# A change to a kernel

A Trainium2 kernel in raw Bass. Each change is traced through the code before it is run; then its result is given, and at the end why.

## The inputs

The reference program's inputs, by name, type and shape:

~~~text
x: float32 [128, 32, 512]
itok_B_78_3631: int32 [128]
itok_B_0_15: int32 [128]
itok_B_2_6: int32 [128]
L0_cond_log_dt: float32 [32]
L0_cond_C: float32 [32, 64, 2]
L0_cond_log_A_real: float32 [32, 64]
L0_cond_A_imag: float32 [32, 64]
L0_cond_D: float32 [32]
L1_cond_weights: float32 [16, 32, 32]
L2_cond_weights: float32 [16, 32, 32]
L3_cond_W_gate: float32 [1376, 512]
L3_cond_W_up: float32 [1376, 512]
L3_cond_W_down: float32 [512, 1376]
L3_cond_A_gate: float32 [1, 16, 16, 512]
L3_cond_B_gate: float32 [1, 16, 1376, 16]
L3_cond_A_up: float32 [1, 16, 16, 512]
L3_cond_B_up: float32 [1, 16, 1376, 16]
L3_cond_A_down: float32 [1, 16, 16, 1376]
L3_cond_B_down: float32 [1, 16, 512, 16]
~~~

## The kernel

This version passes the check below. Parts that the changes do not touch are left out, as marked.

~~~python
import math
from contextlib import ExitStack
import concourse.bass as bass
from concourse import mybir
ALU = mybir.AluOpType
ACT = mybir.ActivationFunctionType
F32 = mybir.dt.float32
F32R = mybir.dt.float32r
I32 = mybir.dt.int32
SP, ACTE = mybir.EngineType.SP, mybir.EngineType.Activation
B, C, T = 128, 32, 512
NS = 64
NCOND = 16
F = 1376
NA, RANK = 16, 16
P = 128
KT = T // P
FT = -(-F // P)
FTAIL = F - (FT - 1) * P
FP = FT * P
UI, UN = 32, T // 32
GB = P // C
NG = 2
BB = NG * GB
TB = BB * C
NBLK = B // BB
WGU = 2 * KT * FP
TN = GB * C
NT = B // GB
PAIRS = ((8, 11), (0, 4), (4, 8))
FW = {q: min(b * P, F) - a * P for q, (a, b) in enumerate(PAIRS)}
NAG = 2 * GB * RANK
KW = 2 * F + NAG
OFF_U = F + NAG
NAD = GB * RANK
DW = NAD + T + NAD
DH = (NAD + T) // 2
WA, WAD, WB, WBD = RANK * 2 * KT, RANK * FT, FT * 2 * P, T
WDJ = ((0, 4), (4, 8), (8, 11))
NW = 2 * KT + len(WDJ)
ROUND = 12582912.0
PIC = 3.1415925
# ... lines 43 to 46 left out
K_ID, K_BLK = 0, 128
K_N = 384
K_T, K_PU, K_PV, K_S = 0, 512, 528, 560
K_PN = 568
NTP = 4
NUW = 6
NWE, NUE = 6, 10
NW_KF, NW_T, NW_MLP = 4, 40, 30
UCOLS, VCOLS = C * UN, C * UI
X_SB = UCOLS
X_SBH = UCOLS + C
X_V = UCOLS + 2 * C
X_COS = X_V + VCOLS
X_CB = X_COS + UCOLS
X_N = X_CB + C
def cond_resid_kernel(nc, xT, x, lens, idx, ssm, dskip, cst, cstp, w1t, w2, wall, ta, tad, tb, tbd, out):
    kpad = nc.dram_tensor("kpad", (C, P + T), F32, kind="Internal").ap()
    x1p = nc.dram_tensor("x1p", (B * C, T), F32, kind="Internal").ap()
    tm_d = nc.dram_tensor("tm_d", (NCOND, C, 2, C), F32, kind="Internal").ap()
    x1p_bct = x1p.rearrange("(b c) t -> b c t", c=C)
    ctx = ExitStack()
    with ctx:
        def sem(name):
            return ctx.enter_context(nc.semaphore(name))
        def sbin(stack):
            return lambda name, shape, dt=F32: stack.enter_context(nc.sbuf_tensor(name, shape, dt))
        ps = ctx.enter_context(nc.psum_tensor("ps", [P, 8, 512], F32))
        gub = [ps[:, n, :] for n in range(4)]
        atp = ps[:, 4, :]
# ... lines 76 to 80 left out
        def split_buffers(name, shape):
            hi = sbin(ctx)(name + "_hi", shape, F32R)
            with ExitStack() as raw_only:
                raw = sbin(raw_only)(name + "_raw", shape)
            return hi, raw, sbin(ctx)(name + "_lo", shape, F32R)
        sb = sbin(ctx)
# ... lines 87 to 103 left out
        sb = sbin(ctx)
        mk = sb("mk", [P, T])
        prep = ExitStack()
        sb = sbin(prep)
# ... lines 108 to 111 left out
        sb = sbin(ctx)
# ... lines 113 to 121 left out
        sb = sbin(prep)
# ... lines 123 to 134 left out
        sb = sbin(conv)
# ... lines 136 to 139 left out
        sb = sbin(ctx)
        brs.append(sb("braw1", [P, 4 * 2 * P]))
        bst = sb("bst", [P, 2, 4 * 2 * P], F32R)
        bdst = sb("bdst", [P, T], F32R)
        x3n = sb("x3n", [P, 2, T])
        x3s = [sb("x3_hi", [P, KT, TN], F32R), sb("x3_lo", [P, KT, TN], F32R)]
        x3m = sb("x3m", [P, T])
        act_t = sb("act_t", [P, T])
        ats = [sb("at_hi", [P, T], F32R), sb("at_lo", [P, T], F32R)]
        tm = sb("tm", [P, 2, P])
        ts2 = [sb("t_hi", [P, 2, P], F32R), sb("t_lo", [P, 2, P], F32R)]
        tr2 = sb("tr2", [P, 2, P])
        tdm = sb("tdm", [P, P])
        tdr = sb("tdr", [P, P])
        tds = [sb("td_hi", [P, P], F32R), sb("td_lo", [P, P], F32R)]
        outb = sb("outb", [P, T])
        names = """pk cst cstp small lens w12 zer kf kout wm wms tst tt0 tt1 tt2 tt3 x0
            a1 da dch ph tg kuv kps whi wlo wlv y
            ev yst0 yst1 wz msk
            xin xsum x1hi x1lo wbd x3mm x3n x3t x3hi x3lo
            ag aghi aglo ad adhi adlo b0 b1 bhi blo bd bdhi bdlo
            bfree la tm tmt thi2 tlo2 x3k gu silu mul att atv dn ahi alo td tdm tdt tdhi tdlo accd evac ost""".split() + [
            f"wl{n}" for n in range(NW)] + [f"u{q}" for q in range(C // 2)]
        s = {n: sem("s_" + n) for n in names}
        def at(eng, value):
            return value if isinstance(value, int) else eng.snap(value)
        ident = cs[:, K_ID:K_ID + P]
        tvals = csp[:, K_T:K_T + T]
        def u_pair(q):
            return (ub[:, q] if q < NUW else ua[:, q - NUW] if q < 2 * NUW else ux[:, q - 2 * NUW])
        def load_toeplitz(eng, q):
            src = kpad[2 * q:2 * q + 2, 0:T]
            src = bass.AP(src.tensor, src.offset, [[1, P], [P + T, 2], [1, T]])
            eng.dma_start(tr[:, q % NTP], src).then_inc(s[f"tt{q % NTP}"], 16)
        def load_u(eng, q):
            eng.dma_start(u_pair(q), xT[2 * q:2 * q + 2].rearrange("c p w -> p c w")).then_inc(s[f"u{q}"], 16)
        def entries(engine, i, which, count, lo, hi):
            row = ixs[0:1, bass.ds((i * 2 + which) * BB + lo, hi - lo)]
            _, values = nc.values_load_multi_w_load_instructions(row, engines=(engine,), min_val=0, max_val=count - 1)
            return [bass.ds(v, 1) for v in values]
        pu = csp[:, K_PU:K_PU + UN]
        pv = csp[:, K_PV:K_PV + UI]
        def outer(eng, dst, col, powers, n):
            return eng.tensor_tensor(dst.rearrange("p (h n) -> p h n", n=n),
                                     sm[:, col, :].unsqueeze(2).to_broadcast([P, C, n]),
                                     powers.unsqueeze(1).to_broadcast([P, C, n]), ALU.mult)
        def at_end(n):
            return x3s[n][:].rearrange("p k n -> p (k n)")
        def w_part(gate_up, down, n):
            if n < 2 * KT:
                u, k = n // KT, n % KT
                return gate_up[:, k, u * OFF_U:u * OFF_U + F]
            j0, j1 = WDJ[n - 2 * KT]
            return down[:, j0:j1, NAD:NAD + T]
        def w_hbm(n):
            if n < 2 * KT:
                return wall[:, n * FP:n * FP + F]
            j0, j1 = WDJ[n - 2 * KT]
            return wall[:, WGU + j0 * T:WGU + j1 * T].rearrange("p (j t) -> p j t", t=T)
        def ad_slot(tile, p):
            o = (NAD + T) * p
            return tile[:, :, o:o + NAD]
        def ag_view(tile, u):
            o = F + u * NAD
            return tile[:, :, o:o + NAD].rearrange("p k (b r) -> p k b r", r=RANK)
        def ag_from(u):
            return agraw[:].rearrange("p (b r u k) -> p u k b r", b=GB, u=2, k=KT)[:, u]
        def ad_view(tile, p):
            return ad_slot(tile, p).rearrange("p j (b r) -> p j b r", r=RANK)
        def ad_from():
            return adraw[:].rearrange("p (b r j) -> p j b r", b=GB, j=FT)
        def b_view(p, q):
            n = PAIRS[q][1] - PAIRS[q][0]
            return bst[:, (p + q) % 2, 0:n * 2 * P].rearrange("p (u j f) -> p j u f", u=2, f=P)
        def b_from(p, q):
            n = PAIRS[q][1] - PAIRS[q][0]
            return brs[(p + q) % 2][:, 0:n * 2 * P].rearrange("p (j u f) -> p j u f", u=2, f=P)
        block = ctx.enter_context(nc.Block())
        @block.sync
        def _(sp):
# ... lines 220 to 227 left out
            def load_w(n):
                sp.dma_start(w_part(wg_raw, wd_raw, n), w_hbm(n)).then_inc(s[f"wl{n}"], 16)
# ... lines 230 to 236 left out
            def load_wbd(t, e, p):
                if t is not None:
                    sp.wait_ge(s["x3mm"], t)
                for b in range(GB):
                    p0, p1 = b * C, (b + 1) * C
                    sp.dma_start(wbd[p0:p1, p, :, p0:p1].bitcast(F32), tm_d[e[b]].rearrange("a c l d -> (a c) l d")
                                 ).then_inc(s["wbd"], 16)
            def load_x(t):
                row = at(sp, t * TN)
                sp.wait_ge(s["x3mm"], t)
                sp.dma_start(xa[:], x1p[bass.ds(row, TN), :]).then_inc(s["xin"], 16)
                sp.dma_start(xb[:], x[bass.ds(row, TN), :]).then_inc(s["xin"], 16)
            def load_ag(t, e, first=False):
                if not first:
                    sp.wait_ge(s["aglo"], t)
                for b in range(GB):
                    sp.dma_start(agraw[:, b * WA:(b + 1) * WA], ta[e[b]].rearrange("a p w -> (a p) w")
                                 ).then_inc(s["ag"], 16)
            def load_ad(t, e, first=False):
                if not first:
                    sp.wait_ge(s["adlo"], t)
                for b in range(GB):
                    sp.dma_start(adraw[:, b * WAD:(b + 1) * WAD], tad[e[b]].rearrange("a p w -> (a p) w")
                                 ).then_inc(s["ad"], 16)
            def load_b(t, e, p, q, free=None):
                if free is not None:
                    sp.wait_ge(s["blo"], free)
                    sp.sem_inc(s["bfree"], 1)
                o, w = PAIRS[q][0] * 2 * P, (PAIRS[q][1] - PAIRS[q][0]) * 2 * P
                for b in range(GB):
                    rows = tb[e[b], :, o:o + w].rearrange("a k w -> (a k) w")
                    sp.dma_start(brs[(p + q) % 2][b * 2 * RANK:(b + 1) * 2 * RANK, 0:w],
                                 rows.unsqueeze(1).to_broadcast([RANK, 2, w])).then_inc(s[f"b{(p + q) % 2}"], 16)
            def load_bd(t, e, first=False):
                if not first:
                    sp.wait_ge(s["bdlo"], t)
                for b in range(GB):
                    rows = tbd[e[b]].rearrange("a k w -> (a k) w")
                    sp.dma_start(bdraw[b * 2 * RANK:(b + 1) * 2 * RANK, :],
                                 rows.unsqueeze(1).to_broadcast([RANK, 2, T])).then_inc(s["bd"], 16)
            def store_out(t):
                row = at(sp, t * TN)
                sp.wait_ge(s["evac"], t + 1)
                sp.dma_start(out[bass.ds(row, TN), :], outb[:]).then_inc(s["ost"], 16)
            def mix_data(t, e, p):
                load_x(t)
                load_wbd(t - 1, e, p)
            def tile_io(t, p, here, there, mixes, first=False, last=False):
                if not last:
                    load_ag(t + 1, there)
                    load_ad(t + 1, there)
                load_b(t, here, p, 2, t * 3 + 1)
                if not last:
                    load_b(t + 1, there, 1 - p, 0, t * 3 + 2)
                if mixes is not None:
                    mix_data(t + 2, mixes, p)
                if not first:
                    store_out(t - 1)
                if not last:
                    load_b(t + 1, there, 1 - p, 1, t * 3 + 3)
                    load_bd(t + 1, there)
            def block_io(i, first=False, last=False):
                here = entries(SP, i, 0, NA, 0, BB)
                there = None if last else entries(SP, i + 1, 0, NA, 0, GB)
                mixes = None if last else entries(SP, i + 1, 1, NCOND, 0, BB)
                if first:
                    load_b(0, here[0:GB], 0, 1)
                tile_io(i * 2, 0, here[0:GB], here[GB:], None if last else mixes[0:GB], first=first)
                tile_io(i * 2 + 1, 1, here[GB:], there, None if last else mixes[GB:], last=last)
            sp.wait_ge(s["kout"], 32)
            for q in range(NTP):
                load_toeplitz(sp, q)
            sp.wait_ge(s["small"], 32)
            sp.wait_ge(s["wz"], 1)
            sp.wait_ge(s["tst"], 16)
# ... lines 312 to 334 left out
            def to_tile(c):
                sp.dma_start(xa[c:P:C, :], yo[0:GB, c // 2 % 2, c % 2, :]).then_inc(s["x0"], 16)
            def store_y(q):
                sp.dma_start(x1p_bct[:, 2 * q:2 * q + 2, :], yo[:, q % 2]).then_inc(s[f"yst{q % 2}"], 16)
# ... lines 339 to 359 left out
            sp.wait_ge(s["yst1"], 16 * C // 4)
            load_x(1)
            block_io(0, first=True)
            with sp.Fori(1, NBLK - 1) as i:
                block_io(i)
            block_io(NBLK - 1, last=True)
            for n, cols in enumerate((slice(0, DH), slice(DH, T))):
                sp.wait_ge(s["evac"], NT + n)
                sp.dma_start(out[(NT - 1) * TN:NT * TN, cols], outb[:, cols]).then_inc(s["ost"], 16)
            sp.wait_ge(s["ost"], 16 * (NT + 1))
        @block.gpsimd
        def _(pool):
            nc.gpsimd.memset(zer[:], 0.0).then_inc(s["zer"], 1)
            nc.gpsimd.memset(wbd[:].bitcast(F32), 0.0).then_inc(s["wz"], 1)
            def w_low(n):
                pool.wait_ge(s["whi"], n + 1)
                nc.gpsimd.tensor_tensor(w_part(wg_lo, wd_lo, n), w_part(wg_raw, wd_raw, n),
                                        w_part(wg_hi, wd_hi, n).bitcast(F32), ALU.subtract).then_inc(s["wlo"], 1)
            pool.wait_ge(s["kf"], 1)
            for n in (0, 1, 2, 3, 4, 5, 8, 9, 10):
                w_low(n)
            sub = nc.gpsimd.tensor_tensor
            def x_sum(t):
                pool.wait_ge(s["xin"], t * 32)
                sub(xa[:], xa[:], xb[:], ALU.add).then_inc(s["xsum"], 1)
            def x1_low(t):
                pool.wait_ge(s["x1hi"], t + 1)
                sub(x1_lo[:], xa[:], x1_hi[:].bitcast(F32), ALU.subtract).then_inc(s["x1lo"], 1)
            def ag_low(t):
                pool.wait_ge(s["aghi"], t + 1)
                for u in range(2):
                    last = sub(ag_view(wg_lo, u), ag_from(u), ag_view(wg_hi, u).bitcast(F32), ALU.subtract)
                last.then_inc(s["aglo"], 1)
            def ad_low(t, p):
                pool.wait_ge(s["adhi"], t + 1)
                sub(ad_view(wd_lo, p), ad_from(), ad_view(wd_hi, p).bitcast(F32), ALU.subtract).then_inc(s["adlo"], 1)
            def b_low(t, p, q):
                pool.wait_ge(s["bhi"], t * 3 + q + 1)
                v = b_view(p, q)
                sub(v, b_from(p, q), v.bitcast(F32), ALU.subtract).then_inc(s["blo"], 1)
            def bd_low(t):
                pool.wait_ge(s["bdhi"], t + 1)
                sub(bdst[:], bdraw[:], bdst[:].bitcast(F32), ALU.subtract).then_inc(s["bdlo"], 1)
            ag_low(0)
            ad_low(0, 0)
            b_low(0, 0, 0)
            def tile_lows(t, p, last=False):
                if not last:
                    x_sum(t + 1)
                    x1_low(t + 1)
                b_low(t, p, 1)
                if not last:
                    ag_low(t + 1)
                b_low(t, p, 2)
                bd_low(t)
                if not last:
                    ad_low(t + 1, 1 - p)
                    b_low(t + 1, 1 - p, 0)
            with pool.Fori(0, NBLK - 1) as i:
                tile_lows(i * 2, 0)
                tile_lows(i * 2 + 1, 1)
            tile_lows(NT - 2, 0)
            tile_lows(NT - 1, 1, last=True)
        @block.scalar
        def _(act):
            def w_high(chunks):
                for n in chunks:
                    act.wait_ge(s[f"wl{n}"], 16)
                    nc.scalar.activation(w_part(wg_hi, wd_hi, n), w_part(wg_raw, wd_raw, n), ACT.Copy
                                         ).then_inc(s["whi"], 1)
# ... lines 430 to 444 left out
            wm3 = wmp.rearrange("c (s d) -> c s d", d=C)
            nc.scalar.activation(wms[:, :, 0, :].bitcast(F32R), wm3, ACT.Copy).then_inc(s["wms"], 1)
            w_high(range(1, NWE))
            act.wait_ge(s["kf"], 1)
# ... lines 449 to 452 left out
            copy = nc.scalar.activation
            def x1_high(t):
                act.wait_ge(s["xsum"], t + 1)
                copy(x1_hi[:], xa[:], ACT.Copy).then_inc(s["x1hi"], 1)
            def x3_copy(t):
                act.wait_ge(s["x3mm"], t + 1)
                copy(x3m[:], misc, ACT.Copy).then_inc(s["x3n"], 1)
            def x3_keep(t, p, free=None):
                act.wait_ge(s["x3n"], t + 1)
                if free is not None:
                    act.wait_ge(s["evac"], free)
                copy(x3n[:, p, :], x3m[:], ACT.Copy).then_inc(s["x3k"], 1)
            def x3_high(t, free=None):
                act.wait_ge(s["x3t"], t + 1)
                if free is not None:
                    act.wait_ge(s["gu"], free)
                copy(x3s[0][:].rearrange("p k n -> p (k n)"), misc, ACT.Copy).then_inc(s["x3hi"], 1)
            def ag_high(t, first=False):
                act.wait_ge(s["ag"], (t + 1) * 16 * GB)
                if not first:
                    act.wait_ge(s["la"], t)
                for u in range(2):
                    last = copy(ag_view(wg_hi, u), ag_from(u), ACT.Copy)
                last.then_inc(s["aghi"], 1)
            def ad_high(t, p, free=None):
                act.wait_ge(s["ad"], (t + 1) * 16 * GB)
                if free is not None:
                    act.wait_ge(s["td"], free)
                copy(ad_view(wd_hi, p), ad_from(), ACT.Copy).then_inc(s["adhi"], 1)
            def b_high(t, p, q, free=None):
                slot = (p + q) % 2
                act.wait_ge(s[f"b{slot}"], (t * 3 + q - slot) * 8 * GB + 16 * GB)
                if free is not None:
                    act.wait_ge(s["gu"], free)
                copy(b_view(p, q), b_from(p, q), ACT.Copy, scale=odd[:, 0:1]).then_inc(s["bhi"], 1)
            def bd_high(t, first=False):
                act.wait_ge(s["bd"], (t + 1) * 16 * GB)
                if not first:
                    act.wait_ge(s["accd"], t)
                copy(bdst[:], bdraw[:], ACT.Copy, scale=odd[:, 0:1]).then_inc(s["bdhi"], 1)
            def silu(t, p, q):
                w = FW[q]
                act.wait_ge(s["gu"], t * 3 + q + 1)
                copy(act_t[:, 0:w], gub[2 * ((p + q) % 2)][:, 0:w], ACT.Silu).then_inc(s["silu"], 1)
            def a_high(t, q, to=None):
                n = PAIRS[q][1] - PAIRS[q][0]
                if q == 0:
                    act.wait_ge(s["att"], t + 1)
                elif to is not None:
                    act.wait_ge(s["att"], NT + 1)
                else:
                    act.wait_ge(s["dn"], t * 2 + q)
                    act.wait_ge(s["atv"], t * 2 + q)
                copy((ats[0] if to is None else to)[:, 0:n * P], atp[:, 0:n * P], ACT.Copy).then_inc(s["ahi"], 1)
            def t_high(t):
                act.wait_ge(s["tmt"], t + 1)
                copy(ts2[0][:], tr2[:], ACT.Copy).then_inc(s["thi2"], 1)
            def td_high(t):
                act.wait_ge(s["tdt"], t + 1)
                copy(tds[0][:], tdr[:], ACT.Copy).then_inc(s["tdhi"], 1)
            ag_high(0, True)
            ad_high(0, 0)
# ... lines 515 to 518 left out
            act.wait_ge(s["yst0"], 16 * C // 4)
            act.wait_ge(s["yst1"], 16 * C // 4)
            b_high(0, 0, 0)
            x3_copy(0)
            x3_high(0)
            x3_keep(0, 0)
            def tile_act(t, p, first=False, last=False):
                if not first:
                    silu(t - 1, 1 - p, 2)
                if not last:
                    x1_high(t + 1)
                if not first:
                    a_high(t - 1, 2)
                t_high(t)
                if not last:
                    x3_copy(t + 1)
                b_high(t, p, 1, None if first else t * 3)
                silu(t, p, 0)
                if not last:
                    ag_high(t + 1)
                a_high(t, 0)
                if not first:
                    td_high(t - 1)
                b_high(t, p, 2, t * 3 + 1)
                silu(t, p, 1)
                bd_high(t, first)
                if not last:
                    x3_keep(t + 1, 1 - p, None if first else t)
                    ad_high(t + 1, 1 - p, None if first else t)
                    b_high(t + 1, 1 - p, 0, t * 3 + 2)
                a_high(t, 1)
                if not last:
                    x3_high(t + 1, t * 3 + 3)
            tile_act(0, 0, first=True)
            tile_act(1, 1)
            with act.Fori(1, NBLK - 1) as i:
                tile_act(i * 2, 0)
                tile_act(i * 2 + 1, 1)
            tile_act(NT - 2, 0)
            tile_act(NT - 1, 1, last=True)
            silu(NT - 1, 1, 2)
            a_high(NT - 1, 2, at_end(0))
            td_high(NT - 1)
        @block.vector
        def _(dve):
            chain = [0]
            def link(ins):
                chain[0] += 1
                ins.then_inc(s["dch"], 1)
                dve.wait_ge(s["dch"], chain[0])
            V = nc.vector
            def w_low(n):
                dve.wait_ge(s["whi"], n + 1)
                V.tensor_tensor(w_part(wg_lo, wd_lo, n), w_part(wg_raw, wd_raw, n),
                                w_part(wg_hi, wd_hi, n).bitcast(F32), ALU.subtract).then_inc(s["wlv"], 1)
            def v(n):
                return sm[:, n, :]
            DT, EA, A_, BI, TH = 0, 1, 2, 3, 4
# ... lines 577 to 622 left out
            def pair(n):
                return sm[:, n:n + 2, :]
            def twice(a):
                return a.unsqueeze(1).to_broadcast([P, 2, C])
# ... lines 627 to 667 left out
            V.tensor_tensor(wms[:, :, 1, :].bitcast(F32R), wmp.rearrange("c (s d) -> c s d", d=C),
                            wms[:, :, 0, :], ALU.subtract).then_inc(s["wms"], 1)
            for n in range(2):
                dve.wait_ge(s["kps"], n + 1)
                last = V.tensor_scalar(kf[:].rearrange("i h j -> i (h j)")[:, n * 512:(n + 1) * 512], kp[n], 2.0,
                                       None, ALU.mult)
            link(last)
            dve.wait_ge(s["small"], 32)
            d0 = kf[0:1, :, 0:1].rearrange("i h j -> i (h j)")
            V.tensor_tensor(d0, d0, dsk[:], ALU.add).then_inc(s["kf"], 1)
            link(V.tensor_scalar(atp[:, 2 * P:3 * P], ident, 0.0, None, ALU.mult))
            link(V.tensor_reduce(odd[:], ident.rearrange("p (n e) -> p n e", e=2)[:, :, 1:2], mybir.AxisListType.XY, ALU.add))
            link(V.tensor_reduce(mask4[:], ident.rearrange("p (b e) -> p b e", b=GB), mybir.AxisListType.X, ALU.add))
            V.tensor_scalar(mask[:].rearrange("p (b r) -> p b r", b=GB), mask4[:].unsqueeze(2).to_broadcast([P, GB, RANK]),
                            0.5, None, ALU.mult).then_inc(s["msk"], 1)
            dve.wait_ge(s["msk"], 1)
            for h in range(C):
# ... lines 685 to 692 left out
            def x3_low(t):
                dve.wait_ge(s["x3hi"], t + 1)
                tt(x3s[1][:].rearrange("p k n -> p (k n)"), misc, x3s[0][:].rearrange("p k n -> p (k n)").bitcast(F32),
                   ALU.subtract).then_inc(s["x3lo"], 1)
            def turn(to, of, blocks):
                for i, j in blocks:
                    rows, cols = slice(i * C, (i + 1) * C), slice(j * C, (j + 1) * C)
                    last = V.transpose(to[cols].rearrange("f (k n) -> f k n", n=P)[:, :, rows],
                                       of[rows].rearrange("n (k f) -> n k f", f=P)[:, :, cols])
                return last
            GRID = [(i, j) for i in range(GB) for j in range(GB)]
            def x3_turn(t, part, done=False):
                dve.wait_ge(s["x3n"], t + 1)
                last = turn(misc, x3m[:], part)
                if done:
                    last.then_inc(s["x3t"], 1)
            def a_turn(t, q):
                dve.wait_ge(s["mul"], t * 3 + q + 1)
                turn(atp, act_t[:], GRID).then_inc(s["atv"], 1)
            def t_mask(t, p):
                dve.wait_ge(s["la"], t + 1)
                dup = [2, NAD, 2]
                tt(tm[:].rearrange("p u (n e) -> p u n e", e=2),
                   gub[2 * (p % 2)][:, FW[0]:FW[0] + NAG].rearrange("p (u n) -> p u n", u=2).unsqueeze(3).to_broadcast([P] + dup),
                   mask[:].unsqueeze(1).unsqueeze(3).to_broadcast([P] + dup), ALU.mult).then_inc(s["tm"], 1)
            def t_turn(t):
                dve.wait_ge(s["tm"], t + 1)
                V.transpose(tr2[:].rearrange("p u n -> p (u n)"), tm[:].rearrange("p u n -> p (u n)")
                            ).then_inc(s["tmt"], 1)
            def td_turn(t):
                dve.wait_ge(s["tdm"], t + 1)
                V.transpose(tdr[:], tdm[:]).then_inc(s["tdt"], 1)
            def t_low(t):
                dve.wait_ge(s["thi2"], t + 1)
                tt(ts2[1][:], tr2[:], ts2[0][:].bitcast(F32), ALU.subtract).then_inc(s["tlo2"], 1)
            def act_mul(t, p, q):
                w = FW[q]
                dve.wait_ge(s["silu"], t * 3 + q + 1)
                tt(act_t[:, 0:w], act_t[:, 0:w], gub[2 * ((p + q) % 2) + 1][:, 0:w], ALU.mult).then_inc(s["mul"], 1)
            def a_low(t, q, to=None):
                n = PAIRS[q][1] - PAIRS[q][0]
                hi, lo = to or ats
                dve.wait_ge(s["ahi"], t * 3 + q + 1)
                tt(lo[:, 0:n * P], atp[:, 0:n * P], hi[:, 0:n * P].bitcast(F32), ALU.subtract
                   ).then_inc(s["alo"], 1)
            def td_mask(t, p):
                dve.wait_ge(s["td"], t + 1)
                cols = acc[0][:, 0:NAD] if p == 0 else acc[1][:, DH - NAD:DH]
                dup = [NAD, 2]
                tt(tdm[:].rearrange("p (n e) -> p n e", e=2), cols.unsqueeze(2).to_broadcast([P] + dup),
                   mask[:].unsqueeze(2).to_broadcast([P] + dup), ALU.mult).then_inc(s["tdm"], 1)
            def td_low(t):
                dve.wait_ge(s["tdhi"], t + 1)
                tt(tds[1][:], tdr[:], tds[0][:].bitcast(F32), ALU.subtract).then_inc(s["tdlo"], 1)
            def out_sum(t, p, stored=None):
                dve.wait_ge(s["accd"], t + 1)
                dve.wait_ge(s["x3k"], t + 1)
                if stored is not None:
                    dve.wait_ge(s["ost"], stored)
                cut = DH - NAD if p == 0 else DH
                left = acc[0][:, NAD:DH] if p == 0 else acc[0]
                right = acc[1] if p == 0 else acc[1][:, 0:DH - NAD]
                tt(outb[:, 0:cut], left, x3n[:, p, 0:cut], ALU.add)
                tt(outb[:, cut:T], right, x3n[:, p, cut:T], ALU.add).then_inc(s["evac"], 1)
            dve.wait_ge(s["x0"], 16 * (5 + GB))
            tt(xa[:], xa[:], xb[:], ALU.add).then_inc(s["xsum"], 1)
            dve.wait_ge(s["x1hi"], 1)
            tt(x1_lo[:], xa[:], x1_hi[:].bitcast(F32), ALU.subtract).then_inc(s["x1lo"], 1)
            x3_low(0)
            def tile_dve(t, p, first=False, second=False, last=False):
                if not first:
                    act_mul(t - 1, 1 - p, 2)
                    a_turn(t - 1, 2)
                t_mask(t, p)
                t_turn(t)
                if not first:
                    a_low(t - 1, 2)
                t_low(t)
                if not last:
                    x3_turn(t + 1, GRID[0:8])
                act_mul(t, p, 0)
                if not last:
                    x3_turn(t + 1, GRID[8:16], True)
                if not first:
                    td_mask(t - 1, 1 - p)
                    td_turn(t - 1)
                a_low(t, 0)
                if not first:
                    td_low(t - 1)
                    out_sum(t - 1, 1 - p, None if second else (t - 1) * 16)
                act_mul(t, p, 1)
                a_turn(t, 1)
                a_low(t, 1)
                if not last:
                    x3_low(t + 1)
            tile_dve(0, 0, first=True)
            tile_dve(1, 1, second=True)
            with dve.Fori(1, NBLK - 1) as i:
                tile_dve(i * 2, 0)
                tile_dve(i * 2 + 1, 1)
            tile_dve(NT - 2, 0)
            tile_dve(NT - 1, 1, last=True)
            act_mul(NT - 1, 1, 2)
            a_low(NT - 1, 2, (at_end(0), at_end(1)))
            td_mask(NT - 1, 1)
            td_turn(NT - 1)
            td_low(NT - 1)
            dve.wait_ge(s["x3k"], NT)
            dve.wait_ge(s["ost"], (NT - 1) * 16)
            for n, (bank, cols) in enumerate(((acc[0], slice(0, DH)), (acc[1][:, 0:DH - NAD], slice(DH, T)))):
                dve.wait_ge(s["accd"], NT + n)
                tt(outb[:, cols], bank, x3n[:, 1, cols], ALU.add).then_inc(s["evac"], 1)
        @block.tensor
        def _(pe):
# ... lines 807 to 824 left out
            PASSES = ((0, 0), (0, 1), (1, 0))
            def keep_warm(bank, n):
                for _ in range(n):
                    mm(bank[:, 0:2 * P], wg_hi[:, 0, 0:P], wg_hi[:, 0, 0:2 * P], start=True, stop=True)
# ... lines 829 to 846 left out
            def mix(t, p):
                pe.wait_ge(s["x1hi"], t + 1)
                pe.wait_ge(s["wbd"], (t + 1) * 16 * GB)
                mm(misc, wbd[:, p, 0, :], x1_hi[:], start=True, stop=False)
                mm(misc, wbd[:, p, 1, :], x1_hi[:], start=False, stop=False)
                pe.wait_ge(s["x1lo"], t + 1)
                mm(misc, wbd[:, p, 0, :], x1_lo[:], start=False, stop=True).then_inc(s["x3mm"], 1)
            def chunk(p, q, u):
                bank = gub[2 * ((p + q) % 2) + u]
                w = FW[q]
                o = u * OFF_U + PAIRS[q][0] * P
                n = w + NAG if (q == 0 and u == 0) else w
                for k in range(KT):
                    for a, b in PASSES:
                        last = mm(bank[:, 0:n], x3s[a][:, k, :], wgs[b][:, k, o:o + n],
                                  start=(k == 0 and a + b == 0), stop=False, skip_group_check=True)
                return last
            def lora_b(t, p, q):
                pe.wait_ge(s["blo"], t * 3 + q + 1)
                w = FW[q]
                n = (PAIRS[q][1] - PAIRS[q][0]) * P
                for u in range(2):
                    for a in range(2):
                        last = mm(gub[2 * ((p + q) % 2) + u][:, 0:w], ts2[a][:, u, :],
                                  bst[:, (p + q) % 2, u * n:u * n + w], start=False, stop=(a == 1),
                                  skip_group_check=True)
                last.then_inc(s["gu"], 1)
            def a_turn(t, q):
                pe.wait_ge(s["mul"], t * 3 + q + 1)
                j0, j1 = PAIRS[q]
                for j in range(j0, j1):
                    m = P if j < FT - 1 else FTAIL
                    o = (j - j0) * P
                    last = nc.tensor.transpose(atp[0:m, o:o + P], act_t[:, o:o + m], ident)
                last.then_inc(s["att"], 1)
            def down(t, p, q, blocks=None):
                pe.wait_ge(s["alo"], t * 3 + q + 1)
                j0, j1 = PAIRS[q]
                for j in range(j0, j1) if blocks is None else blocks:
                    m = P if j < FT - 1 else FTAIL
                    for a, b in PASSES:
                        for h in range(2):
                            o = NAD * p + h * DH
                            last = mm(acc[h], ats[a][0:m, (j - j0) * P:(j - j0 + 1) * P], wds[b][0:m, j, o:o + DH],
                                      start=(q == 0 and j == j0 and a + b == 0), stop=False, skip_group_check=True)
                if blocks is None:
                    last.then_inc(s["td" if q == 2 else "dn"], 1)
            def down_half(h, blocks):
                j0 = PAIRS[2][0]
                o = NAD + h * DH
                for j in blocks:
                    for a, b in PASSES:
                        last = mm(acc[h], at_end(a)[:, (j - j0) * P:(j - j0 + 1) * P], wds[b][:, j, o:o + DH],
                                  start=False, stop=False, skip_group_check=True)
                return last
            def lora_b_down(t, p):
                pe.wait_ge(s["tdlo"], t + 1)
                pe.wait_ge(s["bdlo"], t + 1)
                cut = DH - NAD if p == 0 else DH
                left = acc[0][:, NAD:DH] if p == 0 else acc[0]
                right = acc[1] if p == 0 else acc[1][:, 0:DH - NAD]
                for a in range(2):
                    mm(left, tds[a][:], bdst[:, 0:cut], start=False, stop=(a == 1), skip_group_check=True)
                    last = mm(right, tds[a][:], bdst[:, cut:T], start=False, stop=(a == 1), skip_group_check=True)
                last.then_inc(s["accd"], 1)
            keep_warm(atp, NW_MLP)
            mix(0, 0)
# ... lines 914 to 917 left out
            last.then_inc(s["x3t"], 1)
            keep_warm(atp, 12)
            pe.wait_ge(s["ev"], C)
            pe.wait_ge(s["wlo"], 6)
            pe.wait_ge(s["wlv"], 2)
            def tile_pe(t, p, first=False, last=False):
                pe.wait_ge(s["x3lo"], t + 1)
                pe.wait_ge(s["aglo"], t + 1)
                chunk(p, 0, 0).then_inc(s["la"], 1)
                chunk(p, 0, 1)
                if not last:
                    mix(t + 1, 1 - p)
                if not first:
                    pe.wait_ge(s["mul"], t * 3)
                chunk(p, 1, 0)
                pe.wait_ge(s["tlo2"], t + 1)
                lora_b(t, p, 0)
                if not first:
                    down(t - 1, 1 - p, 2)
                a_turn(t, 0)
                chunk(p, 1, 1)
                if not first:
                    lora_b_down(t - 1, 1 - p)
                lora_b(t, p, 1)
                chunk(p, 2, 0)
                if not first:
                    pe.wait_ge(s["evac"], t)
                else:
                    pe.wait_ge(s["wlo"], 9)
                pe.wait_ge(s["adlo"], t + 1)
                down(t, p, 0)
                chunk(p, 2, 1)
                lora_b(t, p, 2)
                if not last:
                    down(t, p, 1)
            tile_pe(0, 0, first=True)
            tile_pe(1, 1)
            with pe.Fori(1, NBLK - 1) as i:
                tile_pe(i * 2, 0)
                tile_pe(i * 2 + 1, 1)
            tile_pe(NT - 2, 0)
            tile_pe(NT - 1, 1, last=True)
            j0, j1 = PAIRS[1]
            down(NT - 1, 1, 1, range(j0, j0 + 2))
            a_turn(NT - 1, 2)
            down(NT - 1, 1, 1, range(j0 + 2, j1))
            pe.wait_ge(s["alo"], NT * 3)
            j0, j1 = PAIRS[2]
            down_half(1, range(j0, j1)).then_inc(s["td"], 1)
            down_half(0, range(j0, j0 + 2))
            down_half(0, range(j0 + 2, j1))
            pe.wait_ge(s["tdlo"], NT)
            pe.wait_ge(s["bdlo"], NT)
            for bank, cols in ((acc[0], slice(0, DH)), (acc[1][:, 0:DH - NAD], slice(DH, T))):
                for a in range(2):
                    last = mm(bank, tds[a][:], bdst[:, cols], start=False, stop=(a == 1), skip_group_check=True)
                last.then_inc(s["accd"], 1)
def kernel(**inputs):
    import numpy as np
# ... lines 977 to 982 left out
    def twice(a):
        return np.concatenate([a.T, a.T], axis=0)
# ... lines 985 to 1000 left out
    def hidden(w):
        o = np.zeros((P, KT, FP), np.float32)
        o[:, :, :F] = w.T.reshape(KT, P, F).transpose(1, 0, 2)
        return o.reshape(P, KT * FP)
# ... lines 1005 to 1028 left out
    for name, a in arrays.items():
        a = np.ascontiguousarray(a)
        feeds["in_" + name] = a
        args.append(nc.dram_tensor("in_" + name, a.shape, mb.dt.from_np(a.dtype), kind="ExternalInput").ap())
    args.append(nc.dram_tensor("out_x", (B * C, T), mb.dt.from_np(np.dtype("float32")), kind="ExternalOutput").ap())
# ... lines 1034 to 1037 left out
~~~

## The check

Each version is built for the chip and then run in the instruction-level simulator with its race detector on. The run must end, and the outputs must be finite and agree with the reference within bounds. A version can fail by a data race, a semaphore race, a deadlock, NaN or inf, wrong values, a read of memory that it has not written, or a refusal by the build. The simulator fills memory that was never written with NaN and refuses most reads of bytes that still belong to an earlier tile. The race detector takes semaphore waits and drains, with what follows from them, as order. Queue order serves between TensorE's matmuls and transposes, except in the row-tile case below; on another engine it does not order a compute instruction's write after an earlier compute instruction's read, whatever the distance. It also counts as data races, when nothing orders them, two engines on one PSUM bank and 32-partition quadrant, reads included; two matmuls from different row tiles of one tiling mode into one bank and quadrant; and two Pool instructions in which different Q7 cores both read or both write the same 16 partitions, the cores being counted from each operand's start partition. A wait on an engine's compute instruction covers its earlier compute instructions. Most reads of SBUF or PSUM bytes last written under another tensor's name are refused, padding included.

## Change 1, to the kernel above

~~~diff
--- before.py
+++ after.py
@@ -145,6 +145,7 @@
         x3s = [sb("x3_hi", [P, KT, TN], F32R), sb("x3_lo", [P, KT, TN], F32R)]
         x3m = sb("x3m", [P, T])
         act_t = sb("act_t", [P, T])
+        a_raw = sb("a_raw", [P, T])
         ats = [sb("at_hi", [P, T], F32R), sb("at_lo", [P, T], F32R)]
         tm = sb("tm", [P, 2, P])
         ts2 = [sb("t_hi", [P, 2, P], F32R), sb("t_lo", [P, 2, P], F32R)]
@@ -158,7 +159,7 @@
             ev yst0 yst1 wz msk
             xin xsum x1hi x1lo wbd x3mm x3n x3t x3hi x3lo
             ag aghi aglo ad adhi adlo b0 b1 bhi blo bd bdhi bdlo
-            bfree la tm tmt thi2 tlo2 x3k gu silu mul att atv dn ahi alo td tdm tdt tdhi tdlo accd evac ost""".split() + [
+            bfree la tm tmt thi2 tlo2 x3k gu silu mul att atv dn ahi alo td tdm tdt tdhi tdlo accd evac aend ost""".split() + [
             f"wl{n}" for n in range(NW)] + [f"u{q}" for q in range(C // 2)]
         s = {n: sem("s_" + n) for n in names}
         def at(eng, value):
@@ -278,23 +279,23 @@
                 row = at(sp, t * TN)
                 sp.wait_ge(s["evac"], t + 1)
                 sp.dma_start(out[bass.ds(row, TN), :], outb[:]).then_inc(s["ost"], 16)
-            def mix_data(t, e, p):
-                load_x(t)
-                load_wbd(t - 1, e, p)
-            def tile_io(t, p, here, there, mixes, first=False, last=False):
+            def tile_io(t, p, here, there, mixes, first=False, second=False, last=False):
                 if not last:
                     load_ag(t + 1, there)
+                if mixes is not None:
+                    load_wbd(t + 1, mixes, p)
+                if not first:
+                    load_bd(t, here)
+                load_b(t, here, p, 2, t * 3 + 1)
+                if mixes is not None:
+                    load_x(t + 2)
+                if not last:
+                    load_b(t + 1, there, 1 - p, 0, t * 3 + 2)
                     load_ad(t + 1, there)
-                load_b(t, here, p, 2, t * 3 + 1)
-                if not last:
-                    load_b(t + 1, there, 1 - p, 0, t * 3 + 2)
-                if mixes is not None:
-                    mix_data(t + 2, mixes, p)
-                if not first:
-                    store_out(t - 1)
+                if not first and not second:
+                    store_out(t - 2)
                 if not last:
                     load_b(t + 1, there, 1 - p, 1, t * 3 + 3)
-                    load_bd(t + 1, there)
             def block_io(i, first=False, last=False):
                 here = entries(SP, i, 0, NA, 0, BB)
                 there = None if last else entries(SP, i + 1, 0, NA, 0, GB)
@@ -302,7 +303,7 @@
                 if first:
                     load_b(0, here[0:GB], 0, 1)
                 tile_io(i * 2, 0, here[0:GB], here[GB:], None if last else mixes[0:GB], first=first)
-                tile_io(i * 2 + 1, 1, here[GB:], there, None if last else mixes[GB:], last=last)
+                tile_io(i * 2 + 1, 1, here[GB:], there, None if last else mixes[GB:], second=first, last=last)
             sp.wait_ge(s["kout"], 32)
             for q in range(NTP):
                 load_toeplitz(sp, q)
@@ -363,6 +364,7 @@
             with sp.Fori(1, NBLK - 1) as i:
                 block_io(i)
             block_io(NBLK - 1, last=True)
+            store_out(NT - 2)
             for n, cols in enumerate((slice(0, DH), slice(DH, T))):
                 sp.wait_ge(s["evac"], NT + n)
                 sp.dma_start(out[(NT - 1) * TN:NT * TN, cols], outb[:, cols]).then_inc(s["ost"], 16)
@@ -400,26 +402,40 @@
             def bd_low(t):
                 pool.wait_ge(s["bdhi"], t + 1)
                 sub(bdst[:], bdraw[:], bdst[:].bitcast(F32), ALU.subtract).then_inc(s["bdlo"], 1)
+            def a_low(t, q):
+                n = PAIRS[q][1] - PAIRS[q][0]
+                pool.wait_ge(s["ahi"], t * 3 + q + 1)
+                sub(ats[1][:, 0:n * P], a_raw[:, 0:n * P], ats[0][:, 0:n * P].bitcast(F32), ALU.subtract
+                    ).then_inc(s["alo"], 1)
             ag_low(0)
             ad_low(0, 0)
             b_low(0, 0, 0)
-            def tile_lows(t, p, last=False):
-                if not last:
-                    x_sum(t + 1)
-                    x1_low(t + 1)
+            x_sum(1)
+            x1_low(1)
+            def tile_lows(t, p, first=False, ahead=True, last=False):
+                if not first:
+                    a_low(t - 1, 2)
                 b_low(t, p, 1)
+                if ahead:
+                    x_sum(t + 2)
+                b_low(t, p, 2)
+                a_low(t, 0)
                 if not last:
                     ag_low(t + 1)
-                b_low(t, p, 2)
+                    ad_low(t + 1, 1 - p)
+                if ahead:
+                    x1_low(t + 2)
+                a_low(t, 1)
                 bd_low(t)
                 if not last:
-                    ad_low(t + 1, 1 - p)
                     b_low(t + 1, 1 - p, 0)
-            with pool.Fori(0, NBLK - 1) as i:
+            tile_lows(0, 0, first=True)
+            tile_lows(1, 1)
+            with pool.Fori(1, NBLK - 1) as i:
                 tile_lows(i * 2, 0)
                 tile_lows(i * 2 + 1, 1)
-            tile_lows(NT - 2, 0)
-            tile_lows(NT - 1, 1, last=True)
+            tile_lows(NT - 2, 0, ahead=False)
+            tile_lows(NT - 1, 1, ahead=False, last=True)
         @block.scalar
         def _(act):
             def w_high(chunks):
@@ -490,20 +506,23 @@
                 if not first:
                     act.wait_ge(s["accd"], t)
                 copy(bdst[:], bdraw[:], ACT.Copy, scale=odd[:, 0:1]).then_inc(s["bdhi"], 1)
-            def silu(t, p, q):
+            def silu(t, p, q, turned=None):
                 w = FW[q]
                 act.wait_ge(s["gu"], t * 3 + q + 1)
+                if turned is not None:
+                    act.wait_ge(s["atv"], turned)
                 copy(act_t[:, 0:w], gub[2 * ((p + q) % 2)][:, 0:w], ACT.Silu).then_inc(s["silu"], 1)
-            def a_high(t, q, to=None):
+            def a_high(t, q, free=None):
                 n = PAIRS[q][1] - PAIRS[q][0]
-                if q == 0:
-                    act.wait_ge(s["att"], t + 1)
-                elif to is not None:
-                    act.wait_ge(s["att"], NT + 1)
-                else:
+                act.wait_ge(s["atv"], t * 3 + q + 1)
+                if q > 0:
                     act.wait_ge(s["dn"], t * 2 + q)
-                    act.wait_ge(s["atv"], t * 2 + q)
-                copy((ats[0] if to is None else to)[:, 0:n * P], atp[:, 0:n * P], ACT.Copy).then_inc(s["ahi"], 1)
+                elif free is not None:
+                    act.wait_ge(s["td"], free)
+                copy(ats[0][:, 0:n * P], a_raw[:, 0:n * P], ACT.Copy).then_inc(s["ahi"], 1)
+            def a_high_last():
+                act.wait_ge(s["att"], 1)
+                copy(at_end(0), atp, ACT.Copy).then_inc(s["ahi"], 1)
             def t_high(t):
                 act.wait_ge(s["tmt"], t + 1)
                 copy(ts2[0][:], tr2[:], ACT.Copy).then_inc(s["thi2"], 1)
@@ -522,42 +541,44 @@
             x3_copy(0)
             x3_high(0)
             x3_keep(0, 0)
-            def tile_act(t, p, first=False, last=False):
-                if not first:
-                    silu(t - 1, 1 - p, 2)
-                if not last:
-                    x1_high(t + 1)
+            x1_high(1)
+            def tile_act(t, p, first=False, ahead=True, last=False):
+                if not first:
+                    silu(t - 1, 1 - p, 2, t * 3 - 1)
+                    a_high(t - 1, 1)
+                t_high(t)
+                b_high(t, p, 1, None if first else t * 3)
+                if not last:
+                    ag_high(t + 1)
+                    x3_copy(t + 1)
                 if not first:
                     a_high(t - 1, 2)
-                t_high(t)
-                if not last:
-                    x3_copy(t + 1)
-                b_high(t, p, 1, None if first else t * 3)
-                silu(t, p, 0)
-                if not last:
-                    ag_high(t + 1)
-                a_high(t, 0)
+                silu(t, p, 0, None if first else t * 3)
+                a_high(t, 0, None if first else t)
                 if not first:
                     td_high(t - 1)
                 b_high(t, p, 2, t * 3 + 1)
-                silu(t, p, 1)
+                if not last:
+                    b_high(t + 1, 1 - p, 0, t * 3 + 2)
+                silu(t, p, 1, t * 3 + 1)
                 bd_high(t, first)
                 if not last:
+                    x3_high(t + 1, t * 3 + 3)
+                if ahead:
+                    x1_high(t + 2)
+                if not last:
+                    ad_high(t + 1, 1 - p, None if first else t)
                     x3_keep(t + 1, 1 - p, None if first else t)
-                    ad_high(t + 1, 1 - p, None if first else t)
-                    b_high(t + 1, 1 - p, 0, t * 3 + 2)
-                a_high(t, 1)
-                if not last:
-                    x3_high(t + 1, t * 3 + 3)
             tile_act(0, 0, first=True)
             tile_act(1, 1)
             with act.Fori(1, NBLK - 1) as i:
                 tile_act(i * 2, 0)
                 tile_act(i * 2 + 1, 1)
-            tile_act(NT - 2, 0)
-            tile_act(NT - 1, 1, last=True)
-            silu(NT - 1, 1, 2)
-            a_high(NT - 1, 2, at_end(0))
+            tile_act(NT - 2, 0, ahead=False)
+            tile_act(NT - 1, 1, ahead=False, last=True)
+            silu(NT - 1, 1, 2, NT * 3 - 1)
+            a_high(NT - 1, 1)
+            a_high_last()
             td_high(NT - 1)
         @block.vector
         def _(dve):
@@ -675,7 +696,6 @@
             dve.wait_ge(s["small"], 32)
             d0 = kf[0:1, :, 0:1].rearrange("i h j -> i (h j)")
             V.tensor_tensor(d0, d0, dsk[:], ALU.add).then_inc(s["kf"], 1)
-            link(V.tensor_scalar(atp[:, 2 * P:3 * P], ident, 0.0, None, ALU.mult))
             link(V.tensor_reduce(odd[:], ident.rearrange("p (n e) -> p n e", e=2)[:, :, 1:2], mybir.AxisListType.XY, ALU.add))
             link(V.tensor_reduce(mask4[:], ident.rearrange("p (b e) -> p b e", b=GB), mybir.AxisListType.X, ALU.add))
             V.tensor_scalar(mask[:].rearrange("p (b r) -> p b r", b=GB), mask4[:].unsqueeze(2).to_broadcast([P, GB, RANK]),
@@ -706,9 +726,12 @@
                 last = turn(misc, x3m[:], part)
                 if done:
                     last.then_inc(s["x3t"], 1)
-            def a_turn(t, q):
+            def a_turn(t, q, free=None):
+                n = PAIRS[q][1] - PAIRS[q][0]
                 dve.wait_ge(s["mul"], t * 3 + q + 1)
-                turn(atp, act_t[:], GRID).then_inc(s["atv"], 1)
+                if free is not None:
+                    dve.wait_ge(s["alo"], free)
+                turn(a_raw[:, 0:n * P], act_t[:, 0:n * P], GRID).then_inc(s["atv"], 1)
             def t_mask(t, p):
                 dve.wait_ge(s["la"], t + 1)
                 dup = [2, NAD, 2]
@@ -729,12 +752,9 @@
                 w = FW[q]
                 dve.wait_ge(s["silu"], t * 3 + q + 1)
                 tt(act_t[:, 0:w], act_t[:, 0:w], gub[2 * ((p + q) % 2) + 1][:, 0:w], ALU.mult).then_inc(s["mul"], 1)
-            def a_low(t, q, to=None):
-                n = PAIRS[q][1] - PAIRS[q][0]
-                hi, lo = to or ats
-                dve.wait_ge(s["ahi"], t * 3 + q + 1)
-                tt(lo[:, 0:n * P], atp[:, 0:n * P], hi[:, 0:n * P].bitcast(F32), ALU.subtract
-                   ).then_inc(s["alo"], 1)
+            def a_low_last():
+                dve.wait_ge(s["ahi"], NT * 3)
+                tt(at_end(1), atp, at_end(0).bitcast(F32), ALU.subtract).then_inc(s["aend"], 1)
             def td_mask(t, p):
                 dve.wait_ge(s["td"], t + 1)
                 cols = acc[0][:, 0:NAD] if p == 0 else acc[1][:, DH - NAD:DH]
@@ -759,32 +779,31 @@
             dve.wait_ge(s["x1hi"], 1)
             tt(x1_lo[:], xa[:], x1_hi[:].bitcast(F32), ALU.subtract).then_inc(s["x1lo"], 1)
             x3_low(0)
+            V.tensor_scalar(act_t[:, 2 * P:3 * P], ident, 0.0, None, ALU.mult)
             def tile_dve(t, p, first=False, second=False, last=False):
+                t_mask(t, p)
                 if not first:
                     act_mul(t - 1, 1 - p, 2)
-                    a_turn(t - 1, 2)
-                t_mask(t, p)
                 t_turn(t)
-                if not first:
-                    a_low(t - 1, 2)
                 t_low(t)
+                if not first:
+                    a_turn(t - 1, 2, t * 3 - 1)
                 if not last:
                     x3_turn(t + 1, GRID[0:8])
                 act_mul(t, p, 0)
-                if not last:
-                    x3_turn(t + 1, GRID[8:16], True)
+                a_turn(t, 0, None if first else t * 3)
                 if not first:
                     td_mask(t - 1, 1 - p)
                     td_turn(t - 1)
-                a_low(t, 0)
-                if not first:
                     td_low(t - 1)
+                if not last:
+                    x3_turn(t + 1, GRID[8:16], True)
+                act_mul(t, p, 1)
+                if not first:
                     out_sum(t - 1, 1 - p, None if second else (t - 1) * 16)
-                act_mul(t, p, 1)
-                a_turn(t, 1)
-                a_low(t, 1)
                 if not last:
                     x3_low(t + 1)
+                a_turn(t, 1, t * 3 + 1)
             tile_dve(0, 0, first=True)
             tile_dve(1, 1, second=True)
             with dve.Fori(1, NBLK - 1) as i:
@@ -793,7 +812,7 @@
             tile_dve(NT - 2, 0)
             tile_dve(NT - 1, 1, last=True)
             act_mul(NT - 1, 1, 2)
-            a_low(NT - 1, 2, (at_end(0), at_end(1)))
+            a_low_last()
             td_mask(NT - 1, 1)
             td_turn(NT - 1)
             td_low(NT - 1)
@@ -921,6 +940,8 @@
             pe.wait_ge(s["wlo"], 6)
             pe.wait_ge(s["wlv"], 2)
             def tile_pe(t, p, first=False, last=False):
+                if not first:
+                    pe.wait_ge(s["mul"], t * 3 - 1)
                 pe.wait_ge(s["x3lo"], t + 1)
                 pe.wait_ge(s["aglo"], t + 1)
                 chunk(p, 0, 0).then_inc(s["la"], 1)
@@ -930,26 +951,26 @@
                 if not first:
                     pe.wait_ge(s["mul"], t * 3)
                 chunk(p, 1, 0)
+                if not first:
+                    down(t - 1, 1 - p, 1)
                 pe.wait_ge(s["tlo2"], t + 1)
                 lora_b(t, p, 0)
+                chunk(p, 1, 1)
                 if not first:
                     down(t - 1, 1 - p, 2)
-                a_turn(t, 0)
-                chunk(p, 1, 1)
+                lora_b(t, p, 1)
+                pe.wait_ge(s["mul"], t * 3 + 1)
+                chunk(p, 2, 0)
                 if not first:
                     lora_b_down(t - 1, 1 - p)
-                lora_b(t, p, 1)
-                chunk(p, 2, 0)
+                chunk(p, 2, 1)
+                lora_b(t, p, 2)
                 if not first:
                     pe.wait_ge(s["evac"], t)
                 else:
                     pe.wait_ge(s["wlo"], 9)
                 pe.wait_ge(s["adlo"], t + 1)
                 down(t, p, 0)
-                chunk(p, 2, 1)
-                lora_b(t, p, 2)
-                if not last:
-                    down(t, p, 1)
             tile_pe(0, 0, first=True)
             tile_pe(1, 1)
             with pe.Fori(1, NBLK - 1) as i:
@@ -957,11 +978,9 @@
                 tile_pe(i * 2 + 1, 1)
             tile_pe(NT - 2, 0)
             tile_pe(NT - 1, 1, last=True)
-            j0, j1 = PAIRS[1]
-            down(NT - 1, 1, 1, range(j0, j0 + 2))
             a_turn(NT - 1, 2)
-            down(NT - 1, 1, 1, range(j0 + 2, j1))
-            pe.wait_ge(s["alo"], NT * 3)
+            down(NT - 1, 1, 1)
+            pe.wait_ge(s["aend"], 1)
             j0, j1 = PAIRS[2]
             down_half(1, range(j0, j1)).then_inc(s["td"], 1)
             down_half(0, range(j0, j0 + 2))
~~~

### Trace

1. Hunks, in diff order.
- New SBUF tensor `a_raw` [128, 512] F32; new semaphore `aend`.
- `tile_io`: `mix_data` is dissolved. `load_wbd(t + 1)` goes ahead of `load_x(t + 2)`, `load_bd` moves to the tile that uses it, `load_ad` moves later, stores trail by two tiles, and one `store_out(NT - 2)` is added at the end.
- Pool: `a_low` arrives, `x_sum`/`x1_low` run two tiles ahead, tile 0 is peeled.
- ACT: `silu` waits `atv`, `a_high` reads `a_raw`, `a_high_last` is new, the order changes.
- DVE: `a_turn` writes `a_raw` for every q, `a_low_last` is new, the zeroing moves from `atp` to `act_t`.
- - PE: `a_turn` remains only at the end; `down` for q=1 is delayed by a tile; `mul` waits are added.

2. Shapes. `PAIRS` gives q=0 blocks 8..10 (352 real columns of 384), and q=1 and q=2 four blocks each (512). `turn(a_raw[:, 0:384], act_t[:, 0:384])` reads columns 352:384, which q=0 never fills. For t=0, `V.tensor_scalar(act_t[:, 2 * P:3 * P], ident, 0.0, ...)` writes them; later, q=2's finite values sit there. `down` uses `m = FTAIL` = 96 rows for block 10, so the surplus is unused. ACT's first `silu` overwrites 256:352 after `gu`>=1, which follows `tlo2` from DVE after the zeroing. Ordered.

3. Is `atp` fully written for `copy(at_end(0), atp, ...)` after its zeroing was removed? The PE `a_turn(NT - 1, 2)` does blocks 4..7, each 128 rows by 128 columns: all 512 columns. `att` reaches 1, as waited. The PE increment also follows every chunk that read `x3s`. `aend` is incremented once and waited once.

4. Counts. `atv`, `ahi` and `alo` each run (t,0),(t,1),(t,2) = 3t+1..3t+3 on their one engine. At the end `atv` and `alo` stop at 3NT-1 and `a_high_last` brings `ahi` to 3NT, which `a_low_last` waits for. `dn` is 2t+1 after `down(t, p, 0)`; `a_high(t,1)` waits that, and `a_high(t,2)` waits 2t+2. `td` ends at NT through `down_half(1, ...)`. They agree.

5. Reuse of `a_raw`, `act_t`, `ats`. `a_turn(t - 1, 2, t * 3 - 1)` waits for `a_low(t-1,1)`, which itself waited on ACT's read; the 3t and 3t+1 cases are alike. `silu` waits for the preceding turn through `atv`. `ats[1]` is rewritten only after `ahi`, which followed `dn` or `td`. Pool's operands are in SBUF, all starting at partition 0, so the Q7 cores keep to their own partitions.

6. PSUM banks. Slot (p+q)%2: tile t's q=0 reuses the slot of (t-1,1), now guarded by `pe.wait_ge(s["mul"], t * 3 - 1)`; q=1 by `t * 3`; q=2 by `t * 3 + 1`. `t_mask` reads bank 2p while PE is in bank 2p+1 or the other pair; `lora_b(t,p,0)` returns to 2p only after `tlo2`. The `acc` banks keep the `tdlo` and `evac` waits. On `misc`, `mix(t+1)` follows `x3lo`.

7. ACT write after ACT read: `x3_keep(t+1)` reads `x3m` at the end of tile t, and `x3_copy(t+2)` writes it in tile t+1. Between them `t_high(t+1)` waits `tmt`, whose `t_turn` follows `act_mul(t, ..., 2)`, which waited on `silu(t,2)`, an ACT instruction later than the keep. Covered.

8. Deadlock, middle tile t. PE runs q=0, mixes t+1, and waits `mul` 3t, supplied by DVE after `t_mask`. `down(t-1,1)` needs Pool's `a_low(t-1,1)`, fed by ACT's second step in tile t. `lora_b(t,0)` needs `b_low(t,0)`, next but one on Pool. `down(t-1,2)` needs ACT past `x3_copy(t+1)`, fed by `mix(t+1)`. Pool's `x_sum(t+2)` needs SP's `load_x(t+2)`, behind `blo`>=3t+1 only. `out_sum(t-1)` needs `store_out(t-2)`, behind `blo`>=3t+2 and `adlo`>=t+1. `down(t,0)` needs `evac`>=t and `a_low(t,0)`. No cycle. For t=2, `out_sum(1)` waits `ost`>=16, given by `store_out(0)` in the same SP tile. At the end `store_out(NT - 2)` gives (NT-1)*16.

9. Other SP loads. `load_bd(t)` waits `bdlo`>=t, so the previous set is consumed before the next is issued. `load_x(t+2)` waits `x3mm`>=t+2, so `xin` never carries two loads at once. `b0`/`b1` stay split by slot with `blo` between. The stores remain one at a time on `ost`.

10. `wbd` remains: four DMAs of 16 per set, one semaphore for both slots. PE waits `pe.wait_ge(s["wbd"], (t + 1) * 16 * GB)`: `mix(1)` at 128, `mix(2)` at 192. Can set t+2 be in flight while set t+1 still is? Before the change, `mix_data` called `load_x(t + 2)` first, whose `sp.wait_ge(s["x3mm"], t)` meant `x3mm`>=t+2: `mix(t+1)` had finished, so set t+1 had landed.
Now `load_wbd(t + 1, mixes, p)` comes first, with only `x3mm`>=t+1, i.e. `mix(t)`. That protects the bytes of slot p, since `mix(t)` was the last reader. It does not say that set t+1, in slot 1-p, has landed.

11. Search for another order. In tile t=1, SP issues set 3 after `aglo`>=2 and `x3mm`>=2. Set 2 was issued in tile 0. SP's waits since then are `blo` up to 3, `x3mm`>=2 (`mix(1)`) and `adlo`>=1. None follows `mix(2)`, the only printed waiter on set 2. So `mix(2)`'s wait for 192 can be met by set 3's increments while part of set 2 is outstanding. The Trainium skill's DMA page warns of exactly this: two DMAs in flight sharing one semaphore let a wait pass early, as engine completions of the later one fill the count; it also says completion on an issuing queue is not FIFO. A middle tile is the same with larger numbers. At the last pair no set is loaded, but the loop has met it already.

12. Limits. How the prologue issues sets 0 and 1 lies in left-out SP lines; sets 2 and 3 are in printed code and do not depend on it. The space total cannot be formed (2 KiB added).

13. Weighing. Data hazards, counts, banks and progress close. The one open fault is the `wbd` semaphore: a wait that increments of two unordered DMA sets can meet, once `load_x`'s stronger `x3mm` wait no longer precedes it. It would appear around tile 0 or 1 as a semaphore race, ahead of any data race on `wbd` with the same root. The forecast is a semaphore race; the doubt is whether the detector treats DMAs of one queue as ordered.

Verdict before the run: it fails with a semaphore race (chance of passing: 30 in 100).

### Result

The version passed the check. It also gave the right result on a Trainium2 chip.

## Why change 1 passed

A near version failed with a semaphore race:

~~~text
SemaphoreRace: PE (I-4664) waits for semaphore $170 s_alo >= 95, which can be met by Pool (I-1934) (incremented it to 95) and also by DVE (I-3204) (incremented it to 96): on hardware the wait may pass after either.
~~~

From that version to this one:

~~~diff
--- before.py
+++ after.py
@@ -160,5 +160,5 @@
             xin xsum x1hi x1lo wbd x3mm x3n x3t x3hi x3lo
             ag aghi aglo ad adhi adlo b0 b1 bhi blo bd bdhi bdlo
-            bfree la tm tmt thi2 tlo2 x3k gu silu mul att atv dn ahi alo td tdm tdt tdhi tdlo accd evac ost""".split() + [
+            bfree la tm tmt thi2 tlo2 x3k gu silu mul att atv dn ahi alo td tdm tdt tdhi tdlo accd evac aend ost""".split() + [
             f"wl{n}" for n in range(NW)] + [f"u{q}" for q in range(C // 2)]
         s = {n: sem("s_" + n) for n in names}
@@ -755,5 +755,5 @@
             def a_low_last():
                 dve.wait_ge(s["ahi"], NT * 3)
-                tt(at_end(1), atp, at_end(0).bitcast(F32), ALU.subtract).then_inc(s["alo"], 1)
+                tt(at_end(1), atp, at_end(0).bitcast(F32), ALU.subtract).then_inc(s["aend"], 1)
             def td_mask(t, p):
                 dve.wait_ge(s["td"], t + 1)
@@ -981,5 +981,5 @@
             a_turn(NT - 1, 2)
             down(NT - 1, 1, 1)
-            pe.wait_ge(s["alo"], NT * 3)
+            pe.wait_ge(s["aend"], 1)
             j0, j1 = PAIRS[2]
             down_half(1, range(j0, j1)).then_inc(s["td"], 1)
~~~

The closest call the near version exposes is the final subtraction. Its message pairs two increments of `s_alo`: Pool's to 95 and DVE's to 96. With NT = 32, `down(NT - 1, 1, 1)` waits `alo` >= 31*3+1+1 = 95. Pool's `a_low` for that chunk waits `ahi` >= 95, and DVE's `a_low_last` waits `ahi` >= 96. Nothing orders the two, so DVE could bring 94 to 95 while Pool had not written `ats[1]`. Here `.then_inc(s["aend"], 1)` and `pe.wait_ge(s["aend"], 1)` leave `alo` to Pool alone. The rule is the message's: a wait must not be reachable by alternative increments, that is, by one it did not count that is ordered neither after the wait nor after those it counted.

The `wbd` order the trace doubted also holds. In tile t, for t of 1 or more, SP passes `aglo` >= t+1 before issuing set t+2. Pool reaches `ag_low(t)` only after `x_sum(t + 1)`, which waits for `load_x(t + 1)`, issued by SP after set t+1. That load spans 128 partitions, hence 16 engines, and per the Trainium skill's DMA page each engine's semaphore write lands after its earlier writes. Set t+1 has therefore landed. Tile 0 is not covered by this path: there `ag_low(0)` stands before `x_sum(1)` on Pool, and set 1 is issued in left-out lines. Whether the detector credits this same path is not shown by a message.

The trace in hindsight. Step 11 went wrong. It listed `aglo`>=2 among SP's waits and dismissed it because no wait followed `mix(2)`. Only the landing of set 2 was needed. In `tile_lows(0, 0, first=True)`, `x_sum(2)` waits `xin` >= 64 and stands before `ag_low(1)`, whose increment makes `aglo` 2; `load_x(2)` is issued after set 2. The step quoted the DMA page's warning that completion is not FIFO without applying the same page's strongly ordered semaphore write: the page's counterexample is a later DMA on one engine, whereas this one uses 16.

Step 10 likewise said "only `x3mm`>=t+1", omitting the `aglo` wait just ahead. Step 8 put `load_x(t+2)` "behind `blo`>=3t+1 only"; it also waits `x3mm` >= t+2, which `mix(t + 1)` supplies without a cycle. Step 9's "one at a time on `ost`" does not hold for the last two half stores, which may overlap; SP's final wait takes both. Steps 3 and 4 counted `aend` and `alo` correctly but did not say why they must be separate.

To carry over. When a move drops a direct wait before a DMA that shares a semaphore, follow each remaining wait back through its engine's earlier instructions to see whether a later 16-engine DMA of that queue has already been awaited. When one step of a counted series moves to another engine, check that it does not increment the same semaphore, unless each increment that a wait does not count is ordered after that wait or after the increments it counts.
